# A change to a kernel

A Trainium2 kernel in raw Bass. Each change is traced through the code before it is run; then its result is given, and at the end why.

## The inputs

The reference program's inputs, by name, type and shape:

~~~text
x: float32 [32, 128, 128]
cond_256: float32 [32, 32]
L0_cond_Wq: float32 [128, 128]
L0_cond_Wk: float32 [128, 128]
L0_cond_Wv: float32 [128, 128]
L0_cond_Wo: float32 [128, 128]
L0_cond_g1w: float32 [128, 32]
L0_cond_g1b: float32 [128]
L0_cond_b1w: float32 [128, 32]
L0_cond_b1b: float32 [128]
L0_cond_g2w: float32 [128, 32]
L0_cond_g2b: float32 [128]
L0_cond_b2w: float32 [128, 32]
L0_cond_b2b: float32 [128]
L0_cond_gate_w: float32 [512, 128]
L0_cond_hid_w: float32 [512, 128]
L0_cond_out_w: float32 [128, 512]
~~~

## The kernel

This version passes the check below. Parts that the changes do not touch are left out, as marked.

~~~python
from contextlib import ExitStack
import concourse.bass as bass
from concourse import mybir
ALU = mybir.AluOpType
ACT = mybir.ActivationFunctionType
AX = mybir.AxisListType
F32 = mybir.dt.float32
F32R = mybir.dt.float32r
BF16 = mybir.dt.bfloat16
EPS = 1e-6
def bass_cond_transformer_block(
    nc: bass.Bass,
# ... lines 13 to 20 left out
):
    L, B, D = x.shape
    DT = cond.shape[0]
    H = 16
    DH = D // H
    HC = ffn_out_w.shape[1]
    NB = 4
    G = B // NB
    W = NB * L
    HALVES = 2
    HH = H // HALVES
    HQ = 4
    BEATS = 2 * NB
    BW = HALVES * HQ * L
    WIN = 2
    PB = NB // WIN
    PW = PB * L
    PIECES = WIN * HC
# ... lines 39 to 62 stand in the diff
    LAST = BEATS * (G - 1) + FINAL + WSTEP
    SPREAD = BEATS * G + RAW + 1 - FFN
    ctx = ExitStack()
    with ctx:
        def sb(name, shape, dt=F32):
            return ctx.enter_context(nc.sbuf_tensor(name, shape, dt))
        def bank(name, width=512):
            return ctx.enter_context(nc.psum_tensor(name, [128, width], F32))
        def sem(name):
            return ctx.enter_context(nc.semaphore(name))
# ... lines 73 to 76 left out
        ffn_in_s = sb("ffn_in_s", [D, 2, HC * 128])
        ffn_out_s = sb("ffn_out_s", [128, HC, D])
        qk_hi = sb("qk_hi", [D, 2, D], F32R)
        qk_lo = sb("qk_lo", [D, 2, D], F32R)
        ffn_hi = sb("ffn_hi", [D, 2, HC * 128], F32R)
        ffn_lo = sb("ffn_lo", [D, 2, HC * 128], F32R)
        mod = sb("mod", [D, 4, B])
# ... lines 84 to 90 stand in the diff
        ms1 = sb("ms1", [L, NB])
        inv1 = sb("inv1", [L, NB])
        xs1 = sb("xs1", [L, 2, NB, D])
# ... lines 94 to 108 stand in the diff
        o_s = sb("o_s", [L, D])
# ... lines 110 to 121 left out
        resid = sb("resid", [L, 2, NB, D])
# ... lines 123 to 130 stand in the diff
        s_modw, s_modb, s_attnw = sem("s_modw"), sem("s_modb"), sem("s_attnw")
        s_ffnin, s_ffnout = sem("s_ffnin"), sem("s_ffnout")
        s_stack = [sem(f"s_stack{u}") for u in range(NBUF)]
        s_shiftrow = [[sem(f"s_shiftrow{u}{b}") for b in range(NB)] for u in range(NBUF)]
        s_out = sem("s_out")
        s_ident0, s_ident, s_mhalf, s_nmax0, s_ones, s_table = (sem("s_ident0"), sem("s_ident"), sem("s_mhalf"),
                                                                sem("s_nmax0"), sem("s_ones"), sem("s_table"))
        s_zero = sem("s_zero")
        s_va0 = [sem(f"s_va0{u}") for u in range(VBUF)]
        s_onerows = [sem(f"s_onerows{u}") for u in range(NBUF)]
        s_zeroq, s_zerok = [sem(f"s_zeroq{u}") for u in range(NBUF)], [sem(f"s_zerok{u}") for u in range(NBUF)]
        s_modp, s_mod, s_whi, s_wlo = sem("s_modp"), sem("s_mod"), sem("s_whi"), sem("s_wlo")
        s_sq1 = sem("s_sq1")
# ... lines 144 to 152 stand in the diff
        s_ms2, s_inv2, s_xs2, s_xt2, s_xn2, s_hi2, s_lo2 = (sem("s_ms2"), sem("s_inv2"), sem("s_xs2"), sem("s_xt2"),
                                                            sem("s_xn2"), sem("s_hi2"), sem("s_lo2"))
        s_up, s_tanh, s_gated, s_h, s_y, s_resid, s_fin = (sem("s_up"), sem("s_tanh"), sem("s_gated"), sem("s_h"),
                                                           sem("s_y"), sem("s_resid"), sem("s_fin"))
        def buf(g):
            return g % NBUF
# ... lines 159 to 169 stand in the diff
            return slice((e * HQ + j) * L, (e * HQ + j + 1) * L)
        def due(T, first, n=1, every=1, since=0, floor=None):
            out = []
            for g in range(since, G):
                for i in range(n):
                    at = BEATS * g + first + every * i
# ... lines 176 to 203 stand in the diff
        @block.sync
        def _(sp):
            def stack_rows(g, dst, parts, part_of, part, ready):
# ... lines 207 to 246 stand in the diff
            sp.dma_start(x_s[:, W:2 * W], x_cols[:, W:2 * W]).then_inc(s_x[1], 16)
            sp.dma_start(attn_w_s[:], attn_w).then_inc(s_attnw, 16)
# ... lines 249 to 257 stand in the diff
                for g, half in due(T, MAXT, 2, HQ):
                    shift_rows(g, half)
                for g, _ in due(T, STACK, since=2):
                    stack(g)
            sp.wait_ge(s_out, 16 * WIN * G)
        @block.tensor
        def _(pe):
            def split_product(dst, w_hi, w_lo, v_hi, v_lo):
                pe.matmul(dst, w_hi, v_hi, start=True, stop=False)
                pe.matmul(dst, w_hi, v_lo, start=False, stop=False)
                return pe.matmul(dst, w_lo, v_hi, start=False, stop=True)
            def a_transpose(g, b, T=None):
                pe.wait_ge(s_xs1, g + 1)
                if T is not None:
                    if scores_in(T) is not None:
# ... lines 273 to 291 stand in the diff
                mm.then_inc(s_v, 1)
# ... lines 293 to 302 stand in the diff
                    half = slice(2 * n * L, 2 * (n + 1) * L)
                    pe.wait_ge(s_lo1, n + 1)
                    mm = split_product(key_dst(0)[:, half], qk_hi[:, 1, :], qk_lo[:, 1, :], xn1_hi[:, half],
                                       xn1_lo[:, half])
# ... lines 307 to 360 stand in the diff
                pe.wait_ge(s_exp, BEATS * g + t + 1)
# ... lines 362 to 368 stand in the diff
                        mm = pe.matmul(pv[VW * j:VW * j + VW, (t % 2) * L:(t % 2 + 1) * L],
                                       va[vbuf(g)][:, t // 2, at:at + VW], p_s[:, (BEATS * g + t) % PBUF, pair_cols(e, j)],
                                       start=(e == 0), stop=(e == HALVES - 1))
                mm.then_inc(s_pv, 1)
            def c_tr2(g, i):
# ... lines 374 to 379 stand in the diff
            def c_tro(g, i):
                pe.wait_ge(s_o, NB * g + i + 1)
                pe.transpose(tok[:, 2 * L:3 * L], o_s[:], ident[:]).then_inc(s_oTp, 1)
# ... lines 383 to 392 left out
            def d_gate_up(g, p):
                w, ch = divmod(p, HC)
                if g == 0 and p == 0:
                    pe.wait_ge(s_wlo, 2)
                if ch == 0:
                    pe.wait_ge(s_lo2, NB * g + PB * (w + 1))
                n = PIECES * g + p
                if 0 < n < SPREAD:
                    pe.wait_ge(s_h, n)
                elif SPREAD <= n < SPREAD + 2:
                    pe.wait_ge(s_max, BEATS * G)
                elif n >= SPREAD + 2:
                    pe.wait_ge(s_h, n - 2)
                cs = slice(ch * 128, ch * 128 + 128)
                hi, lo = (x[:, PB * w:PB * (w + 1), :].rearrange("d b l -> d (b l)") for x in (xn2_hi, xn2_lo))
                split_product(ffn_dst(n)[:, 0:PW], ffn_hi[:, 0, cs], ffn_lo[:, 0, cs], hi, lo)
                split_product(ffn_dst(n)[:, PW:2 * PW], ffn_hi[:, 1, cs], ffn_lo[:, 1, cs], hi, lo).then_inc(s_up, 1)
            def d_out(g, w, half):
# ... lines 411 to 418 stand in the diff
                        pe.wait_ge(s_fin, WIN * g + w)
                pe.wait_ge(s_h, PIECES * g + HC * w + 2 * half + 2)
                for ch in (2 * half, 2 * half + 1):
# ... lines 422 to 432 left out
            for b in range(NB):
                a_transpose(0, b)
            first_key()
# ... lines 436 to 474 stand in the diff
                    for g, half in due(T, OUT + WSTEP * w, 2):
                        d_out(g, w, half)
                for g, i in due(T, WO, NB, 2):
# ... lines 478 to 486 stand in the diff
                    a_key(g)
                for g, _ in due(T, QUERY, since=2):
                    a_query(g)
        @block.scalar
        def _(act):
# ... lines 492 to 497 left out
            def a_norm(g, b):
                act.wait_ge(s_xt1, NB * g + b + 1)
                if b == 0 and g >= 3:
                    act.wait_ge(s_v, g - 2)
                    act.wait_ge(s_lo1, 2 * (g - 2))
                act.activation(xn1[:, g % 3, b, :], xt1_dst(g, b), ACT.Identity,
                               scale=mod[:, 0, bass.ds(g * NB + b, 1)],
                               bias=mod[:, 1, bass.ds(g * NB + b, 1)]).then_inc(s_xn1, 1)
            def a_values(g):
                act.wait_ge(s_v, g + 1)
                if g < VBUF:
                    act.wait_ge(s_va0[g], 3)
                else:
                    act.wait_ge(s_pv, BEATS * (g - VBUF + 1))
                heads = va[vbuf(g)][:].rearrange("l b (e q) -> l (b e) q", e=HALVES)[:, :, 0:HH * VW]
                act.activation(heads.rearrange("l n (h v) -> l n h v", v=VW)[:, :, :, 0:DH],
                               proj[:].rearrange("l (n h d) -> l n h d", h=HH, d=DH), ACT.Copy).then_inc(s_va, 1)
            def a_high(g, ready, src, dst, done):
# ... lines 516 to 525 stand in the diff
                if n >= PBUF:
                    act.wait_ge(s_pv, n - PBUF + 1)
                act.activation(p_s[:, n % PBUF, :], score[:], ACT.Exp, scale=SCALE).then_inc(s_exp, 1)
# ... lines 529 to 553 left out
            def zero_fill(dst, done):
                act.activation(dst, zero[:].to_broadcast([128, dst.shape[1]]), ACT.Copy).then_inc(done, 1)
            def stack_high_queries():
                act.wait_ge(s_qhi, 1)
# ... lines 558 to 571 stand in the diff
                act.activation(mod[:, i, :], tok[:, i * B:(i + 1) * B], ACT.Identity,
                               bias=mod_b_s[:, i:i + 1]).then_inc(s_mod, 1)
            act.wait_ge(s_mod, 4)
# ... lines 575 to 597 stand in the diff
                for g, _ in due(T, QUERY + 1, since=2):
                    a_high(g, s_q, query_dst(g), qp, s_qhi)
                for g, t in due(T, 0, BEATS):
# ... lines 601 to 608 stand in the diff
                    d_tanh(g, p)
                for g, _ in due(T, MEAN, since=4):
                    a_mean(g)
                for g, i in due(T, XT2, NB, 2):
# ... lines 613 to 622 stand in the diff
        def _(dve):
# ... lines 624 to 630 left out
            def a_hi(g, n):
                dve.wait_ge(s_xn1, NB * g + 2 * n + 2)
                if n == 0 and g > 0:
                    dve.wait_ge(s_q, g)
# ... lines 635 to 648 stand in the diff
                                  inv1[:].unsqueeze(2).to_broadcast([L, NB, D]), ALU.mult).then_inc(s_xs1, 1)
            def lo_first(n):
                dve.wait_ge(s_hi1, n + 1)
                at = slice(2 * n * L, 2 * (n + 1) * L)
                dve.tensor_tensor(xn1_lo[:, at], xn1[:, 0, 2 * n:2 * n + 2, :].rearrange("d b l -> d (b l)"),
                                  xn1_hi[:, at].bitcast(F32), ALU.subtract).then_inc(s_lo1, 1)
            def b_max(g, t):
                dve.wait_ge(s_raw, BEATS * g + t + 1)
                if t == 0:
# ... lines 658 to 678 stand in the diff
                heads = tok[:, 0:2 * L].rearrange("l (q v) -> l q v", v=VW)
                dve.reciprocal(rden[:].rearrange("l (q e) -> l q e", e=HALVES),
                               heads[:, :, DEN:DEN + HALVES]).then_inc(s_rden, 1)
# ... lines 682 to 719 left out
            def d_final(g, w):
                dve.wait_ge(s_y, 2 * WIN * g + 2 * w + 2)
                dve.wait_ge(s_resid, WIN * g + w + 1)
                dve.tensor_tensor(x_s[:, window_cols(g, w)], out_dst(g, w)[:, 0:PB * D],
                                  resid[:, g % 2, PB * w:PB * (w + 1), :].rearrange("l b d -> l (b d)"),
# ... lines 725 to 732 stand in the diff
            scale_first(0)
            a_mean(1)
            dve.wait_ge(s_attnw, 16)
            dve.tensor_copy(qk_hi[:], attn_w_s[:, 0:2, :]).then_inc(s_whi, 1)
            for n in range(2):
# ... lines 738 to 758 stand in the diff
                for g, w in due(T, FINAL, WIN, WSTEP):
                    d_final(g, w)
                for g, i in due(T, X1, NB, 2):
                    c_x1(g, i)
# ... lines 763 to 782 stand in the diff
        def _(pool):
# ... lines 784 to 796 left out
            def a_lo(g, n):
                pool.wait_ge(s_hi1, 2 * g + n + 1)
                if n == 0 and g > 0:
                    pool.wait_ge(s_q, g)
# ... lines 801 to 812 stand in the diff
                if n > 0:
# ... lines 814 to 834 left out
            def zero_keys(u):
# ... lines 836 to 841 stand in the diff
                    heads = va[u][:, :, e * HH * VW:(e + 1) * HH * VW].rearrange("l b (h v) -> l b h v", v=VW)
                    pool.memset(heads[:, :, :, DEN + e:DEN + e + 1], 1.0).then_inc(s_va0[u], 1)
            pool.memset(mhalf[:], -0.5).then_inc(s_mhalf, 1)
            pool.memset(ident[:], 0.0).then_inc(s_ident0, 1)
# ... lines 846 to 854 left out
            a_inv(0)
# ... lines 856 to 876 stand in the diff
                    d_scale(g, i)
                for g, i in due(T, HI2, NB, 2):
# ... lines 879 to 889 stand in the diff
                    a_inv(g)
                for g, _ in due(T, SCALE1, since=4):
                    a_scale(g)
def kernel(x, cond_256, L0_cond_Wq, L0_cond_Wk, L0_cond_Wv, L0_cond_Wo, L0_cond_g1w, L0_cond_g1b, L0_cond_b1w,
           L0_cond_b1b, L0_cond_g2w, L0_cond_g2b, L0_cond_b2w, L0_cond_b2b, L0_cond_gate_w, L0_cond_hid_w,
           L0_cond_out_w):
    import numpy as np
    import concourse.bacc as bacc
    from concourse.bass_utils import run_bass_kernel_spmd
# ... lines 899 to 906 stand in the diff
    arrays = {
        "x": x.transpose(1, 0, 2),
# ... lines 909 to 915 stand in the diff
    arrays = {f"in_{n}": np.ascontiguousarray(a) for n, a in arrays.items()}
    nc = bacc.Bacc("TRN2", target_bir_lowering=False, num_devices=1)
    aps = [nc.dram_tensor(n, a.shape, mybir.dt.from_np(a.dtype), kind="ExternalInput").ap() for n, a in arrays.items()]
    batch, length, _ = x.shape
# ... lines 920 to 923 left out
~~~

## The check

Each version is built for the chip and then run in the instruction-level simulator with its race detector on. The run must end, and the outputs must be finite and agree with the reference within bounds. A version can fail by a data race, a semaphore race, a deadlock, NaN or inf, wrong values, a read of memory that it has not written, or a refusal by the build. The simulator fills memory that was never written with NaN and refuses most reads of bytes that still belong to an earlier tile.

## Change 1, to the kernel above

~~~diff
--- before.py
+++ after.py
@@ -39,24 +39,27 @@
     VW = 32
     VROW = HH * VW + DH
     DEN = HALVES * DH
-    PARTS = 3
-    Q_PART = [0, 0, 0, 1, 1, 2]
-    K_PART = [0, 1, 2, 0, 1, 0]
+    PARTS = 2
+    TILES = 4
+    TROWS = 32
+    STRIDE = 4
+    Q_PART = [0, 0, 1]
+    K_PART = [0, 1, 0]
     NBUF = 3
     VBUF = 2
     PBUF = 3
     MB = NB // 2
     MROWS = H * MB
-    HALF_ROWS = 64
-    RAW_ROWS = 62
+    RAW_ROWS = TROWS - 1
     SHIFT = RAW_ROWS
     STK = 16 * 2 * len(Q_PART)
     SCALE = float(DH) ** -0.5
     assert D == 128 and L == 128 and W == 512 and B % (2 * NB) == 0 and H * DH == D and HC == 4
     MEAN, INV1, SCALE1, XT1, HI1 = -30, -28, -26, -23, -15
-    VALUE, KEY, QUERY = -2, -14, -13
+    VALUE, KEY, QUERY = -7, -14, -13
     STACK = -12
-    RAW, MAXT = -7, -3
+    RAW, MAXT = -5, -2
+    APART = 3
     PV = 1
     OT, TR2, NORM, TRO, WO, X1, INV2, XT2, HI2, RESID = 2, 2, 2, 3, 3, 4, 5, 6, 7, 6
     FFN, OUT, FINAL, WSTEP = 10, 15, 17, HC + 1
@@ -84,7 +87,7 @@
         ident = sb("ident", [128, 128])
         mhalf = sb("mhalf", [128, NB])
         zero = sb("zero", [128, 1])
-        ones = sb("ones", [H * NB, L], BF16)
+        ones = sb("ones", [H * NB, L])
         x_s = sb("x_s", [L, B * D])
         sqx = sb("sqx", [L, NB, D])
         sq1 = sb("sq1", [L, NB])
@@ -94,15 +97,14 @@
         xn1 = sb("xn1", [D, 3, NB, L])
         xn1_hi = sb("xn1_hi", [D, W], F32R)
         xn1_lo = sb("xn1_lo", [D, W], F32R)
-        qp = sb("qp", [D, 2, PARTS, W], BF16)
-        kp = sb("kp", [D, 2, PARTS, W], BF16)
-        q_rest = sb("q_rest", [D, W])
-        k_rest = sb("k_rest", [D, W])
-        qs = [sb(f"qs{u}", [128, HH, W], BF16) for u in range(NBUF)]
-        ks = [sb(f"ks{u}", [128, HH, W], BF16) for u in range(NBUF)]
+        qp = sb("qp", [D, 2, PARTS, W], F32R)
+        kp = sb("kp", [D, 2, PARTS, W], F32R)
+        qs = [sb(f"qs{u}", [128, HQ, W], F32R) for u in range(NBUF)]
+        ks = [sb(f"ks{u}", [128, HQ, W], F32R) for u in range(NBUF)]
         va = [sb(f"va{u}", [L, NB, HALVES * VROW]) for u in range(VBUF)]
         nmax = [sb(f"nmax{u}", [L, 2 * 128]) for u in range(2)]
-        shift = sb("shift", [MROWS, 2, 2, L], BF16)
+        shift = sb("shift", [MROWS, 2, L], F32R)
+        shift_first = sb("shift_first", [H, MB, L], F32R)
         p_s = sb("p_s", [L, PBUF, BW])
         ot_s = sb("ot_s", [128, 2, 2 * L])
         rden = sb("rden", [L, H])
@@ -123,8 +125,8 @@
         score = bank("score", BW)
         raw = bank("raw", BW)
         pv = bank("pv")
-        tok = bank("tok")
-        ffn = bank("ffn")
+        aux = bank("aux", 1024)
+        ffn, tok = aux[:, 0:512], aux[:, 512:1024]
         proj = bank("proj")
         s_x = [sem("s_xin0"), sem("s_xin1")]
         s_xrest = sem("s_xrest")
@@ -144,9 +146,10 @@
         s_ms1, s_inv1, s_xs1, s_xt1, s_xn1, s_hi1, s_lo1 = (sem("s_ms1"), sem("s_inv1"), sem("s_xs1"), sem("s_xt1"),
                                                             sem("s_xn1"), sem("s_hi1"), sem("s_lo1"))
         s_v, s_va = sem("s_v"), sem("s_va")
-        s_q, s_qhi, s_qrest, s_qmid, s_qlo = sem("s_q"), sem("s_qhi"), sem("s_qrest"), sem("s_qmid"), sem("s_qlo")
-        s_k, s_khi, s_krest, s_kmid, s_klo = sem("s_k"), sem("s_khi"), sem("s_krest"), sem("s_kmid"), sem("s_klo")
-        s_raw, s_max, s_maxT, s_shi, s_slo = sem("s_raw"), sem("s_max"), sem("s_maxT"), sem("s_shi"), sem("s_slo")
+        s_q, s_qhi, s_qlo = sem("s_q"), sem("s_qhi"), sem("s_qlo")
+        s_k, s_khi, s_klo = sem("s_k"), sem("s_khi"), sem("s_klo")
+        s_raw, s_max, s_maxT, s_shift = sem("s_raw"), sem("s_max"), sem("s_maxT"), sem("s_shift")
+        s_maxT0, s_shift0 = sem("s_maxT0"), sem("s_shift0")
         s_score, s_exp, s_pv, s_ot, s_tr2, s_rden = (sem("s_score"), sem("s_exp"), sem("s_pv"), sem("s_ot"),
                                                      sem("s_tr2"), sem("s_rden"))
         s_o, s_oTp, s_oT, s_wo, s_x1 = sem("s_o"), sem("s_oTp"), sem("s_oT"), sem("s_wo"), sem("s_x1")
@@ -159,11 +162,12 @@
         def stacked(g):
             return STK * (g // NBUF + 1)
         def shifted(g):
-            return 32 * (g // NBUF + 1)
+            return 16 * (g // NBUF + 1)
         def vbuf(g):
             return g % VBUF
-        def tile_rows(e, n):
-            return slice(HALF_ROWS * e, HALF_ROWS * e + n)
+        def tile_rows(e, t, n):
+            at = TROWS * (2 * (t % 2) + e)
+            return slice(at, at + n)
         def batch_cols(t):
             return slice((t // 2) * L, (t // 2) * L + L)
         def pair_cols(e, j):
@@ -176,28 +180,26 @@
                     if T == (at if floor is None else max(at, floor)):
                         out.append((g, i))
             return out
-        def early(g):
-            return g == 2
         def xt1_dst(g, b):
             if g < 2:
                 return (score[:, 0:L], score[:, 512:512 + L], raw[:, 0:L], raw[:, 512:512 + L])[b]
-            return (tok, ffn)[b % 2][:, 0:L] if early(g) else score[:, (b % 2) * 512:(b % 2) * 512 + L]
+            return score[:, (b % 2) * 512:(b % 2) * 512 + L]
         def raw_dst(g, t):
-            return score if g == 0 and t % 2 and t < HQ else raw
+            return (raw, score, aux, raw, aux, raw, aux, raw)[t] if g == 0 else raw
+        def raw_free(g, t):
+            return BEATS * g + t if g > 0 else (0, 0, 0, 1, 3, 4, 5, 6)[t]
+        def first_maxT(b):
+            return score[0:H, 256:256 + L] if b == 0 else pv[0:H, 3 * L:4 * L]
         def key_dst(g):
-            return pv if g == 1 else proj
+            return pv[:] if g == 1 else proj[:]
         def query_dst(g):
-            return (ffn, tok, proj)[min(g, 2)]
+            return ffn if g == 0 else proj[:]
         def ffn_dst(n):
-            return ffn[:] if n < SPREAD else (raw[:, 0:512], raw[:, 512:1024], ffn[:])[(n - SPREAD) % 3]
+            return ffn if n < SPREAD else (raw[:, 0:512], raw[:, 512:1024], ffn)[(n - SPREAD) % 3]
         def out_dst(g, w):
             return score[:, 0:512] if g == G - 1 and w == WIN - 1 else proj[:]
         def scores_in(T):
             return T if 0 <= T < BEATS * G else None
-        def raws_in(T):
-            if T < 2:
-                return [(0, BEATS - 2 + T)]
-            return due(T, RAW, BEATS)
         def window_cols(g, w):
             return bass.ds(g * W + w * PB * D, PB * D)
         block = ctx.enter_context(nc.Block())
@@ -207,40 +209,37 @@
                 sp.wait_ge(ready, g + 1)
                 for r in range(len(part_of)):
                     if part_of[r] == part:
-                        sp.dma_start(dst[buf(g)][r::DH, :, :].rearrange("p h w -> p (h w)"),
-                                     parts[:, g % 2, part, :]).then_inc(s_stack[buf(g)], 16)
+                        sp.dma_start(dst[buf(g)][r::STRIDE, :, :].rearrange("p j w -> p (j w)").bitcast(F32),
+                                     parts[:, g % 2, part, :].bitcast(F32)).then_inc(s_stack[buf(g)], 16)
             def shift_rows(g, half):
+                sp.wait_ge(s_shift, 2 * g + half if g > 0 else half)
                 for b in range(MB):
-                    for i, ready in enumerate((s_shi, s_slo)):
-                        sp.wait_ge(ready, 2 * g + half + 1)
-                        sp.dma_start(qs[buf(g)][SHIFT + i::HALF_ROWS, :, (MB * half + b) * L:(MB * half + b + 1) * L],
-                                     shift[H * b:H * (b + 1), half, i, :]).then_inc(
-                                         s_shiftrow[buf(g)][MB * half + b], 16)
+                    sp.dma_start(qs[buf(g)][SHIFT::TROWS, :, (MB * half + b) * L:(MB * half + b + 1) * L].bitcast(F32),
+                                 shift[H * b:H * (b + 1), half, :].bitcast(F32)).then_inc(
+                                     s_shiftrow[buf(g)][MB * half + b], 16)
+            def first_shift_rows(b):
+                sp.wait_ge(s_shift0, b + 1)
+                sp.dma_start(qs[0][SHIFT::TROWS, :, b * L:(b + 1) * L].bitcast(F32),
+                             shift_first[:, b, :].bitcast(F32)).then_inc(s_shiftrow[0][b], 16)
             def store(g, w):
                 sp.wait_ge(s_fin, WIN * g + w + 1)
                 sp.dma_start(out.rearrange("l b d -> l (b d)")[:, window_cols(g, w)],
                              x_s[:, window_cols(g, w)]).then_inc(s_out, 16)
+            def one_rows(g):
+                sp.wait_ge(s_zeroq[g], 1)
+                sp.wait_ge(s_zerok[g], 1)
+                sp.wait_ge(s_ones, 1)
+                sp.dma_start(ks[g][SHIFT::TROWS, :, :].rearrange("p j w -> p (j w)").bitcast(F32),
+                             ones[:]).then_inc(s_onerows[g], 16)
             def stack(g):
                 if g >= NBUF:
                     sp.wait_ge(s_score, BEATS * (g - NBUF + 1))
                 else:
-                    sp.wait_ge(s_zeroq[g], 1)
-                    sp.wait_ge(s_zerok[g], 1)
-                    sp.wait_ge(s_ones, 1)
-                    for i in range(2):
-                        sp.dma_start(ks[g][SHIFT + i::HALF_ROWS, :, :].rearrange("p h w -> p (h w)"),
-                                     ones[:]).then_inc(s_onerows[g], 16)
+                    one_rows(g)
                 stack_rows(g, ks, kp, K_PART, 0, s_khi)
-                if g == 0:
-                    stack_rows(g, ks, kp, K_PART, 1, s_kmid)
-                    stack_rows(g, ks, kp, K_PART, 2, s_klo)
-                    stack_rows(g, qs, qp, Q_PART, 1, s_qmid)
-                else:
-                    stack_rows(g, qs, qp, Q_PART, 0, s_qhi)
-                    stack_rows(g, ks, kp, K_PART, 1, s_kmid)
-                    stack_rows(g, ks, kp, K_PART, 2, s_klo)
-                    stack_rows(g, qs, qp, Q_PART, 1, s_qmid)
-                stack_rows(g, qs, qp, Q_PART, 2, s_qlo)
+                stack_rows(g, ks, kp, K_PART, 1, s_klo)
+                stack_rows(g, qs, qp, Q_PART, 0, s_qhi)
+                stack_rows(g, qs, qp, Q_PART, 1, s_qlo)
             x_cols = x.rearrange("l b d -> l (b d)")
             sp.dma_start(x_s[:, 0:W], x_cols[:, 0:W]).then_inc(s_x[0], 16)
             sp.dma_start(mod_b_s[:], mod_b).then_inc(s_modb, 16)
@@ -249,9 +248,17 @@
             sp.dma_start(ffn_in_s[:], ffn_in_w).then_inc(s_ffnin, 16)
             sp.dma_start(ffn_out_s[:], ffn_out_w).then_inc(s_ffnout, 16)
             sp.dma_start(x_s[:, 2 * W:], x_cols[:, 2 * W:]).then_inc(s_xrest, 16)
-            stack(0)
-            stack(1)
-            shift_rows(0, 0)
+            one_rows(0)
+            one_rows(1)
+            stack_rows(0, ks, kp, K_PART, 0, s_khi)
+            stack_rows(0, ks, kp, K_PART, 1, s_klo)
+            stack_rows(0, qs, qp, Q_PART, 1, s_qlo)
+            stack_rows(1, ks, kp, K_PART, 0, s_khi)
+            first_shift_rows(0)
+            stack_rows(1, ks, kp, K_PART, 1, s_klo)
+            stack_rows(1, qs, qp, Q_PART, 0, s_qhi)
+            stack_rows(1, qs, qp, Q_PART, 1, s_qlo)
+            first_shift_rows(1)
             for T in range(LAST + 1):
                 for g, w in due(T, FINAL, WIN, WSTEP):
                     store(g, w)
@@ -273,19 +280,21 @@
                         pe.wait_ge(s_exp, T + 1)
                 elif g == 1:
                     pe.wait_ge(s_xn1, b + 1)
-                elif early(g):
-                    pe.wait_ge(s_xn1, NB * g + max(b - 1, 0))
-                    pe.wait_ge(s_qrest, 2)
+                elif g == 2:
+                    if b < 2:
+                        pe.wait_ge(s_max, 2)
+                    else:
+                        pe.wait_ge(s_xn1, NB * g + b - 1)
                 pe.transpose(xt1_dst(g, b), xs1[:, g % 2, b, :], ident[:]).then_inc(s_xt1, 1)
             def a_values(g):
                 pe.wait_ge(s_xn1, NB * (g + 1))
                 if g == 0:
                     pe.wait_ge(s_attnw, 16)
-                    pe.wait_ge(s_krest, 1)
+                    pe.wait_ge(s_klo, 1)
                 else:
-                    pe.wait_ge(s_qrest, min(g + 2, G))
+                    pe.wait_ge(s_qlo, g + 1)
                 if g >= 3:
-                    pe.wait_ge(s_fin, WIN * (g - 3) + 2)
+                    pe.wait_ge(s_fin, WIN * (g - 3) + 1)
                 for b in range(NB):
                     mm = pe.matmul(proj[:, b * L:(b + 1) * L], xn1[:, g % 3, b, :], attn_w_s[:, 2, :],
                                    start=True, stop=True)
@@ -293,10 +302,8 @@
             def a_key(g):
                 pe.wait_ge(s_lo1, 2 * (g + 1))
                 if g > 1:
-                    pe.wait_ge(s_va, g - 1)
-                if g > 3:
-                    pe.wait_ge(s_fin, WIN * (g - 4) + 1)
-                split_product(key_dst(g)[:], qk_hi[:, 1, :], qk_lo[:, 1, :], xn1_hi[:], xn1_lo[:]).then_inc(s_k, 1)
+                    pe.wait_ge(s_va, g)
+                split_product(key_dst(g), qk_hi[:, 1, :], qk_lo[:, 1, :], xn1_hi[:], xn1_lo[:]).then_inc(s_k, 1)
             def first_key():
                 pe.wait_ge(s_wlo, 1)
                 for n in range(2):
@@ -307,54 +314,84 @@
                 mm.then_inc(s_k, 1)
             def a_query(g):
                 if g == 1:
-                    pe.wait_ge(s_mod, 4)
+                    pe.wait_ge(s_va, 1)
                 elif g > 1:
-                    pe.wait_ge(s_krest, g + 1)
-                split_product(query_dst(g)[:], qk_hi[:, 0, :], qk_lo[:, 0, :], xn1_hi[:], xn1_lo[:]).then_inc(s_q, 1)
-            def b_raw(g, t):
+                    pe.wait_ge(s_klo, g + 1)
+                split_product(query_dst(g), qk_hi[:, 0, :], qk_lo[:, 0, :], xn1_hi[:], xn1_lo[:]).then_inc(s_q, 1)
+            def raw_ready(g, t):
                 if t == 0:
                     pe.wait_ge(s_stack[buf(g)], stacked(g))
-                if g == 0:
+                    if g < NBUF:
+                        pe.wait_ge(s_onerows[g], 16)
+                if g == 0 and t == 0:
+                    pe.wait_ge(s_xn1, 2 * NB)
+                if g == 0 and t == 2:
+                    pe.wait_ge(s_qlo, 1)
+                if raw_free(g, t) > 0:
+                    pe.wait_ge(s_max, raw_free(g, t))
+            def raw_pair(g, t, e, j):
+                return pe.matmul(raw_dst(g, t)[:, pair_cols(e, j)],
+                                 qs[buf(g)][tile_rows(e, t, RAW_ROWS), j, batch_cols(t)],
+                                 ks[buf(g)][tile_rows(e, t, RAW_ROWS), j, batch_cols(t)], start=True, stop=True)
+            def score_ready(g, t):
+                if g == 0 and t < HQ:
+                    if t % 2 == 0:
+                        pe.wait_ge(s_shiftrow[0][t // 2], 16)
                     if t == 0:
-                        pe.wait_ge(s_xn1, 2 * NB)
-                    if t > HQ:
-                        pe.wait_ge(s_max, t)
-                    elif t >= 2:
-                        pe.wait_ge(s_max, t - 1)
-                else:
-                    pe.wait_ge(s_max, BEATS * g + t)
-                for j in range(HQ):
-                    for e in range(HALVES):
-                        h8 = HQ * (t % 2) + j
-                        mm = pe.matmul(raw_dst(g, t)[:, pair_cols(e, j)],
-                                       qs[buf(g)][tile_rows(e, RAW_ROWS), h8, batch_cols(t)],
-                                       ks[buf(g)][tile_rows(e, RAW_ROWS), h8, batch_cols(t)], start=True, stop=True)
-                mm.then_inc(s_raw, 1)
-            def b_maxT(g, half):
-                pe.wait_ge(s_max, BEATS * g + HQ * (half + 1))
-                if g == 0 and half == 0:
-                    pe.wait_ge(s_nmax0, 2)
-                    pe.wait_ge(s_krest, 2)
-                pe.transpose(pv[:, 3 * L:4 * L], nmax[g % 2][:, half * 128:half * 128 + 128],
-                             ident[:]).then_inc(s_maxT, 1)
-            def c_score(g, t):
-                if t % 2 == 0:
+                        pe.wait_ge(s_max, 2)
+                        pe.wait_ge(s_shift0, 1)
+                        pe.wait_ge(s_xn1, 3 * NB)
+                elif t % 2 == 0:
                     pe.wait_ge(s_shiftrow[buf(g)][t // 2], shifted(g))
-                if t == 0 and g < NBUF:
-                    pe.wait_ge(s_onerows[g], 32)
-                if g == 0 and t == 0:
-                    pe.wait_ge(s_max, HQ)
                 for f, b in due(BEATS * g + t - 1, XT1, NB, 2, since=3):
                     pe.wait_ge(s_xn1, NB * f + b + 1)
                 if BEATS * g + t > 0:
                     pe.wait_ge(s_exp, BEATS * g + t)
+            def score_pair(g, t, e, j):
+                return pe.matmul(score[:, pair_cols(e, j)],
+                                 ks[buf(g)][tile_rows(e, t, TROWS), j, batch_cols(t)],
+                                 qs[buf(g)][tile_rows(e, t, TROWS), j, batch_cols(t)], start=True, stop=True)
+            def b_raw(g, t):
+                raw_ready(g, t)
                 for j in range(HQ):
                     for e in range(HALVES):
-                        h8 = HQ * (t % 2) + j
-                        mm = pe.matmul(score[:, pair_cols(e, j)],
-                                       ks[buf(g)][tile_rows(e, HALF_ROWS), h8, batch_cols(t)],
-                                       qs[buf(g)][tile_rows(e, HALF_ROWS), h8, batch_cols(t)], start=True, stop=True)
+                        mm = raw_pair(g, t, e, j)
+                mm.then_inc(s_raw, 1)
+            def b_raw_two(g, t):
+                raw_ready(g, t)
+                raw_ready(g, t + 1)
+                for j in range(HQ):
+                    for e in range(HALVES):
+                        first = raw_pair(g, t, e, j)
+                        if j == HQ - 1 and e == HALVES - 1:
+                            first.then_inc(s_raw, 1)
+                        second = raw_pair(g, t + 1, e, j)
+                second.then_inc(s_raw, 1)
+            def c_score(g, t):
+                score_ready(g, t)
+                for j in range(HQ):
+                    for e in range(HALVES):
+                        mm = score_pair(g, t, e, j)
                 mm.then_inc(s_score, 1)
+            def c_score_and_raw(g, t, f, r):
+                score_ready(g, t)
+                raw_ready(f, r)
+                for j in range(HQ):
+                    for e in range(HALVES):
+                        mm = score_pair(g, t, e, j)
+                        if j == HQ - 1 and e == HALVES - 1:
+                            mm.then_inc(s_score, 1)
+                        nn = raw_pair(f, r, e, j)
+                nn.then_inc(s_raw, 1)
+            def b_maxT(g, half):
+                pe.wait_ge(s_max, BEATS * g + HQ * (half + 1))
+                pe.transpose(pv[:, 3 * L:4 * L], nmax[g % 2][:, half * 128:half * 128 + 128],
+                             ident[:]).then_inc(s_maxT, 1)
+            def b_first_maxT(b):
+                pe.wait_ge(s_max, 2 * (b + 1))
+                if b == 1:
+                    pe.wait_ge(s_klo, 2)
+                pe.transpose(first_maxT(b), nmax[0][:, H * b:H * (b + 1)], ident[:]).then_inc(s_maxT0, 1)
             def c_pv(g, t, T):
                 if t == 0:
                     pe.wait_ge(s_va, g + 1)
@@ -362,7 +399,7 @@
                 for f, i in due(T - 1, XT2, NB, 2):
                     pe.wait_ge(s_xn2, NB * f + i + 1)
                 for f, half in due(T - 1, MAXT, 2, HQ):
-                    pe.wait_ge(s_slo, 2 * f + half + 1)
+                    pe.wait_ge(s_shift, 2 * f + half)
                 for e in range(HALVES):
                     for j in range(HQ):
                         at = e * HH * VW + (HQ * (t % 2) + j) * VW
@@ -374,6 +411,8 @@
                 pe.wait_ge(s_ot, NB * g + i + 1)
                 if NB * g + i > 0:
                     pe.wait_ge(s_x1, NB * g + i)
+                else:
+                    pe.wait_ge(s_max, BEATS - 1)
                 for r in range(2):
                     mm = pe.transpose(tok[:, r * L:(r + 1) * L], ot_s[:, i % 2, r * L:(r + 1) * L], ident[:])
                 mm.then_inc(s_tr2, 1)
@@ -411,8 +450,8 @@
                 if g == 0 and w == 0 and half == 0:
                     pe.wait_ge(s_ffnout, 16)
                 if half == 0:
-                    pe.wait_ge(s_qrest, min(g + 4 + w, G))
-                    pe.wait_ge(s_va, min(g + 3, G))
+                    pe.wait_ge(s_qlo, min(g + 4 + w, G))
+                    pe.wait_ge(s_va, min(g + 3 + w, G))
                     if g == G - 1 and w == WIN - 1:
                         pe.wait_ge(s_exp, BEATS * G)
                     elif g + w > 0:
@@ -436,39 +475,32 @@
             a_query(0)
             for b in range(NB):
                 a_transpose(1, b)
+            a_values(0)
+            b_raw_two(0, 0)
             a_key(1)
+            b_raw_two(0, 2)
+            b_first_maxT(0)
+            for b in range(NB):
+                a_transpose(2, b)
             a_query(1)
-            b_raw(0, 0)
-            b_raw(0, 1)
-            b_raw(0, 2)
-            b_raw(0, 3)
-            b_raw(0, 4)
-            b_maxT(0, 0)
-            a_transpose(2, 0)
-            a_transpose(2, 1)
-            b_raw(0, 5)
-            a_transpose(2, 2)
-            a_transpose(2, 3)
             for T in range(LAST + 1):
                 for g, t in due(T, 0, BEATS):
-                    c_score(g, t)
-                for g, i in due(T - 1, TR2, NB, 2):
-                    if T - 1 < FFN:
-                        c_tr2(g, i)
+                    if T >= APART and due(T, RAW, BEATS):
+                        c_score_and_raw(g, t, *due(T, RAW, BEATS)[0])
+                    else:
+                        c_score(g, t)
                 if T == 0:
-                    a_values(0)
-                for g, t in raws_in(T):
-                    b_raw(g, t)
+                    b_first_maxT(1)
+                    b_raw_two(0, HQ)
                 for g, t in due(T, PV, BEATS):
                     c_pv(g, t, T)
+                if 0 < T < APART:
+                    for g, t in due(T, RAW, BEATS):
+                        b_raw(g, t)
                 for g, i in due(T, TRO, NB, 2):
                     c_tro(g, i)
                 for g, p in due(T, FFN, PIECES):
                     d_gate_up(g, p)
-                for g, half in due(T, MAXT, 2, HQ):
-                    b_maxT(g, half)
-                if T == 1:
-                    b_raw(1, 0)
                 for g, b in due(T, XT1, NB, 2, since=3):
                     a_transpose(g, b, T)
                 for w in range(WIN):
@@ -478,9 +510,10 @@
                     c_wo(g, i)
                 for g, i in due(T, XT2, NB, 2):
                     d_xt2(g, i, T)
+                for g, half in due(T, MAXT, 2, HQ):
+                    b_maxT(g, half)
                 for g, i in due(T, TR2, NB, 2):
-                    if T >= FFN:
-                        c_tr2(g, i)
+                    c_tr2(g, i)
                 for g, _ in due(T, VALUE, since=1):
                     a_values(g)
                 for g, _ in due(T, KEY, since=2):
@@ -516,10 +549,7 @@
                 act.wait_ge(ready, g + 1)
                 if g > 1:
                     act.wait_ge(s_stack[buf(g - 2)], stacked(g - 2))
-                act.activation(dst[:, g % 2, 0, :], src[:], ACT.Copy).then_inc(done, 1)
-            def a_middle(g, ready, rest, dst, done):
-                act.wait_ge(ready, g + 1)
-                act.activation(dst[:, g % 2, 1, :], rest[:], ACT.Copy).then_inc(done, 1)
+                act.activation(dst[:, g % 2, 0, :], src, ACT.Copy).then_inc(done, 1)
             def c_exp(g, t):
                 n = BEATS * g + t
                 act.wait_ge(s_score, n + 1)
@@ -558,14 +588,14 @@
                 act.wait_ge(s_zeroq[0], 1)
                 for r in range(len(Q_PART)):
                     if Q_PART[r] == 0:
-                        act.dma_start(qs[0][r::DH, :, :].rearrange("p h w -> p (h w)"),
-                                      qp[:, 0, 0, :]).then_inc(s_stack[0], 16)
+                        act.dma_start(qs[0][r::STRIDE, :, :].rearrange("p j w -> p (j w)").bitcast(F32),
+                                      qp[:, 0, 0, :].bitcast(F32)).then_inc(s_stack[0], 16)
             act.dma_start(mod_w_s[:], mod_w).then_inc(s_modw, 16)
             act.dma_start(cond_s[:], cond).then_inc(s_modw, 16)
             act.wait_ge(s_mhalf, 1)
             act.activation(th[:, 0, 0:NB], mhalf[:], ACT.Exp).then_inc(s_table, 1)
             act.wait_ge(s_zero, 1)
-            zero_fill(qs[1][:].rearrange("d h w -> d (h w)").bitcast(F32), s_zeroq[1])
+            zero_fill(qs[1][:].rearrange("d j w -> d (j w)"), s_zeroq[1])
             act.wait_ge(s_modp, 1)
             act.wait_ge(s_modb, 16)
             for i in range(4):
@@ -575,23 +605,18 @@
             for b in range(NB):
                 a_norm(0, b)
             a_high(0, s_k, key_dst(0), kp, s_khi)
-            a_middle(0, s_krest, k_rest, kp, s_kmid)
             a_high(0, s_q, query_dst(0), qp, s_qhi)
-            a_norm(1, 0)
-            a_norm(1, 1)
-            a_middle(0, s_qrest, q_rest, qp, s_qmid)
-            a_norm(1, 2)
-            a_norm(1, 3)
             stack_high_queries()
-            a_high(1, s_k, key_dst(1), kp, s_khi)
-            a_high(1, s_q, query_dst(1), qp, s_qhi)
-            a_middle(1, s_krest, k_rest, kp, s_kmid)
+            for b in range(NB):
+                a_norm(1, b)
+            a_values(0)
             a_mean(2)
             zero_fill(va[1][:].rearrange("l b v -> l (b v)"), s_va0[1])
-            a_middle(1, s_qrest, q_rest, qp, s_qmid)
+            a_high(1, s_k, key_dst(1), kp, s_khi)
             a_mean(3)
             for b in range(NB):
                 a_norm(2, b)
+            a_high(1, s_q, query_dst(1), qp, s_qhi)
             for T in range(LAST + 1):
                 for g, _ in due(T, KEY + 1, since=2):
                     a_high(g, s_k, key_dst(g), kp, s_khi)
@@ -601,8 +626,6 @@
                     c_exp(g, t)
                 for g, i in due(T, OT, NB, 2):
                     c_ot(g, i)
-                for g, _ in due(T, KEY + 1, since=2):
-                    a_middle(g, s_krest, k_rest, kp, s_kmid)
                 for g, i in due(T, TRO, NB, 2):
                     c_oT(g, i)
                 for g, p in due(T, FFN, PIECES):
@@ -613,10 +636,6 @@
                     d_norm(g, i)
                 for g, b in due(T, XT1, NB, 2, since=3):
                     a_norm(g, b)
-                for g, _ in due(T, QUERY + 1, since=2):
-                    a_middle(g, s_qrest, q_rest, qp, s_qmid)
-                if T == 0:
-                    a_values(0)
                 for g, _ in due(T, VALUE, since=1):
                     a_values(g)
         @block.vector
@@ -635,14 +654,10 @@
                     dve.wait_ge(s_lo1, 2 * g)
                 dve.tensor_copy(xn1_hi[:, 2 * n * L:2 * (n + 1) * L],
                                 xn1[:, g % 3, 2 * n:2 * n + 2, :].rearrange("d b l -> d (b l)")).then_inc(s_hi1, 1)
-            def a_rest(g, src, parts, rest, high, lowest, done):
+            def a_low(g, src, parts, high, done):
                 dve.wait_ge(high, g + 1)
-                if g > 0:
-                    dve.wait_ge(lowest, g)
-                dve.tensor_tensor(rest[:], src[:], parts[:, g % 2, 0, :], ALU.subtract).then_inc(done, 1)
-            def lowest_first(rest, parts, mid, done):
-                dve.wait_ge(mid, 1)
-                dve.tensor_tensor(parts[:, 0, 2, :], rest[:], parts[:, 0, 1, :], ALU.subtract).then_inc(done, 1)
+                dve.tensor_tensor(parts[:, g % 2, 1, :], src, parts[:, g % 2, 0, :].bitcast(F32),
+                                  ALU.subtract).then_inc(done, 1)
             def scale_first(g):
                 dve.wait_ge(s_inv1, g + 1)
                 dve.tensor_tensor(xs1[:, g], x_s[:, g * W:(g + 1) * W].rearrange("l (b d) -> l b d", b=NB),
@@ -658,21 +673,21 @@
                     if g == 0:
                         dve.wait_ge(s_nmax0, 2)
                     if g >= 2:
-                        dve.wait_ge(s_maxT, 2 * (g - 1))
+                        dve.wait_ge(s_maxT, 2 * (g - 1) - 1)
                 at = 128 * (t // HQ) + H * (t // 2 % MB)
-                heads = nmax[g % 2][:, at:at + H].rearrange("l (e q j) -> l e q j", e=HALVES, q=2)
-                dve.tensor_reduce(heads[:, :, t % 2, :],
+                heads = nmax[g % 2][:, at:at + H].rearrange("l (q e j) -> l q e j", e=HALVES, q=2)
+                dve.tensor_reduce(heads[:, t % 2, :, :],
                                   raw_dst(g, t)[:].rearrange("l (e j m) -> l e j m", e=HALVES, j=HQ),
                                   AX.X, ALU.max, negate=True).then_inc(s_max, 1)
             def b_shift(g, half):
-                dve.wait_ge(s_maxT, 2 * g + half + 1)
+                dve.wait_ge(s_maxT, 2 * g + half)
                 if g > 0:
                     for b in range(MB):
                         dve.wait_ge(s_shiftrow[buf(g - 1)][MB * half + b], shifted(g - 1))
-                dve.tensor_copy(shift[:, half, 0, :], pv[0:MROWS, 3 * L:4 * L]).then_inc(s_shi, 1)
-                dve.wait_ge(s_shi, 2 * g + half + 1)
-                dve.tensor_tensor(shift[:, half, 1, :], pv[0:MROWS, 3 * L:4 * L], shift[:, half, 0, :],
-                                  ALU.subtract).then_inc(s_slo, 1)
+                dve.tensor_copy(shift[:, half, :], pv[0:MROWS, 3 * L:4 * L]).then_inc(s_shift, 1)
+            def b_first_shift(b):
+                dve.wait_ge(s_maxT0, b + 1)
+                dve.tensor_copy(shift_first[:, b, :], first_maxT(b)).then_inc(s_shift0, 1)
             def c_norm(g, i):
                 n = NB * g + i
                 dve.wait_ge(s_tr2, n + 1)
@@ -725,8 +740,6 @@
                                   ALU.add).then_inc(s_fin, 1)
             def zero_queries(u):
                 dve.memset(qs[u][:].bitcast(F32), 0.0).then_inc(s_zeroq[u], 1)
-            def zero_values(u):
-                dve.memset(va[u][:], 0.0).then_inc(s_va0[u], 1)
             dve.memset(ones[:], 1.0).then_inc(s_ones, 1)
             zero_queries(0)
             a_mean(0)
@@ -738,21 +751,22 @@
                 a_hi(0, n)
                 lo_first(n)
             scale_first(1)
-            a_rest(0, key_dst(0), kp, k_rest, s_khi, s_klo, s_krest)
-            a_rest(0, query_dst(0), qp, q_rest, s_qhi, s_qlo, s_qrest)
+            a_low(0, key_dst(0), kp, s_khi, s_klo)
+            a_low(0, query_dst(0), qp, s_qhi, s_qlo)
             a_hi(1, 0)
-            lowest_first(q_rest, qp, s_qmid, s_qlo)
             a_hi(1, 1)
             dve.wait_ge(s_ffnin, 16)
             dve.tensor_copy(ffn_hi[:], ffn_in_s[:]).then_inc(s_whi, 1)
-            zero_values(0)
-            a_rest(1, key_dst(1), kp, k_rest, s_khi, s_klo, s_krest)
             b_max(0, 0)
             b_max(0, 1)
-            a_rest(1, query_dst(1), qp, q_rest, s_qhi, s_qlo, s_qrest)
+            a_low(1, key_dst(1), kp, s_khi, s_klo)
+            b_first_shift(0)
             b_max(0, 2)
             b_max(0, 3)
-            b_shift(0, 0)
+            a_low(1, query_dst(1), qp, s_qhi, s_qlo)
+            a_hi(2, 0)
+            a_hi(2, 1)
+            b_first_shift(1)
             b_max(0, 4)
             b_max(0, 5)
             for T in range(LAST + 1):
@@ -763,20 +777,19 @@
                 for g, i in due(T, HI2, NB, 2):
                     d_hi(g, i)
                 for g, _ in due(T, QUERY + 1, since=2):
-                    a_rest(g, query_dst(g), qp, q_rest, s_qhi, s_qlo, s_qrest)
+                    a_low(g, query_dst(g), qp, s_qhi, s_qlo)
                 for g, _ in due(T, KEY + 1, since=2):
-                    a_rest(g, key_dst(g), kp, k_rest, s_khi, s_klo, s_krest)
-                for g, t in raws_in(T):
-                    b_max(g, t)
+                    a_low(g, key_dst(g), kp, s_khi, s_klo)
+                if T > 0:
+                    for g, t in due(T, RAW, BEATS):
+                        b_max(g, t)
                 for g, half in due(T, MAXT, 2, HQ):
                     b_shift(g, half)
-                if T == 1:
-                    b_max(1, 0)
                 for g, p in due(T, FFN, PIECES):
                     d_hidden(g, p)
                 for g, i in due(T, NORM, NB, 2):
                     c_norm(g, i)
-                for g, _ in due(T, HI1, since=2):
+                for g, _ in due(T, HI1, since=3):
                     a_hi(g, 0)
                     a_hi(g, 1)
         @block.gpsimd
@@ -801,12 +814,6 @@
                 at = slice(2 * n * L, 2 * (n + 1) * L)
                 pool.tensor_tensor(xn1_lo[:, at], xn1[:, g % 3, 2 * n:2 * n + 2, :].rearrange("d b l -> d (b l)"),
                                    xn1_hi[:, at].bitcast(F32), ALU.subtract).then_inc(s_lo1, 1)
-            def a_lowest(g, rest, parts, mid, done):
-                pool.wait_ge(mid, g + 1)
-                if g > 1:
-                    pool.wait_ge(s_stack[buf(g - 2)], stacked(g - 2))
-                pool.tensor_tensor(parts[:, g % 2, 2, :], rest[:], parts[:, g % 2, 1, :],
-                                   ALU.subtract).then_inc(done, 1)
             def d_inv(g, i):
                 n = NB * g + i
                 pool.wait_ge(s_ms2, n + 1)
@@ -836,6 +843,8 @@
                 pool.memset(ks[u][:].bitcast(F32), 0.0).then_inc(s_zerok[u], 1)
             def zero_queries(u):
                 pool.memset(qs[u][:].bitcast(F32), 0.0).then_inc(s_zeroq[u], 1)
+            def zero_values(u):
+                pool.memset(va[u][:], 0.0).then_inc(s_va0[u], 1)
             def surround_values(u):
                 pool.wait_ge(s_va0[u], 1)
                 for e in range(HALVES):
@@ -856,21 +865,21 @@
             pool.wait_ge(s_whi, 1)
             pool.tensor_tensor(qk_lo[:], attn_w_s[:, 0:2, :], qk_hi[:].bitcast(F32), ALU.subtract).then_inc(s_wlo, 1)
             a_inv(1)
-            a_lowest(0, k_rest, kp, s_kmid, s_klo)
+            zero_values(0)
+            surround_values(0)
             a_lo(1, 0)
             a_lo(1, 1)
-            pool.wait_ge(s_whi, 2)
-            pool.tensor_tensor(ffn_lo[:], ffn_in_s[:], ffn_hi[:].bitcast(F32), ALU.subtract).then_inc(s_wlo, 1)
-            a_lowest(1, k_rest, kp, s_kmid, s_klo)
             a_inv(2)
             a_scale(2)
-            a_lowest(1, q_rest, qp, s_qmid, s_qlo)
-            surround_values(0)
             a_inv(3)
+            a_lo(2, 0)
+            a_lo(2, 1)
             a_scale(3)
             zero_queries(2)
             zero_keys(2)
             surround_values(1)
+            pool.wait_ge(s_whi, 2)
+            pool.tensor_tensor(ffn_lo[:], ffn_in_s[:], ffn_hi[:].bitcast(F32), ALU.subtract).then_inc(s_wlo, 1)
             for T in range(LAST + 1):
                 for g, i in due(T, INV2, NB, 2):
                     d_inv(g, i)
@@ -879,11 +888,7 @@
                     d_lo(g, i)
                 for g, w in due(T, RESID, WIN, HC):
                     d_resid(g, w)
-                for g, _ in due(T, KEY + 1, since=2):
-                    a_lowest(g, k_rest, kp, s_kmid, s_klo)
-                for g, _ in due(T, QUERY + 1, since=2):
-                    a_lowest(g, q_rest, qp, s_qmid, s_qlo)
-                for g, _ in due(T, HI1, since=2):
+                for g, _ in due(T, HI1, since=3):
                     a_lo(g, 0)
                     a_lo(g, 1)
                 for g, _ in due(T, INV1, since=4):
@@ -899,8 +904,8 @@
     heads, dim = 16, 128
     x, cond = np.asarray(x), np.asarray(cond_256)
     wq, wk, wv, wo = (np.asarray(w) for w in (L0_cond_Wq, L0_cond_Wk, L0_cond_Wv, L0_cond_Wo))
-    def half_dim_head(w):
-        return w.reshape(2, heads // 2, dim // heads, dim).transpose(0, 2, 1, 3).reshape(dim, dim)
+    def tile_dim_slot(w):
+        return w.reshape(2, 2, heads // 4, dim // heads, dim).transpose(1, 0, 3, 2, 4).reshape(dim, dim)
     def pair_rows(w):
         return w.reshape(2, 2, heads // 4, dim // heads, dim).transpose(1, 2, 0, 3, 4).reshape(dim, dim)
     hid = np.asarray(L0_cond_gate_w).shape[0]
@@ -909,7 +914,7 @@
         "cond": cond.T,
         "mod_w": np.stack([np.asarray(w).T for w in (L0_cond_g1w, L0_cond_b1w, L0_cond_g2w, L0_cond_b2w)], axis=1),
         "mod_b": np.stack([np.asarray(b) for b in (L0_cond_g1b, L0_cond_b1b, L0_cond_g2b, L0_cond_b2b)], axis=1),
-        "attn_w": np.stack([half_dim_head(wq).T, half_dim_head(wk).T, wv.T, pair_rows(wo.T)], axis=1),
+        "attn_w": np.stack([tile_dim_slot(wq).T, tile_dim_slot(wk).T, wv.T, pair_rows(wo.T)], axis=1),
         "ffn_in_w": np.stack([np.asarray(L0_cond_gate_w).T, np.asarray(L0_cond_hid_w).T], axis=1),
         "ffn_out_w": np.asarray(L0_cond_out_w).T.reshape(hid // 128, 128, dim).transpose(1, 0, 2),
     }
~~~

### Trace

1. The diff, hunk by hunk.
- Constants: `PARTS=2`, `TROWS=32`, `STRIDE=4`, `SHIFT=31`, `STK=96`, `VALUE=-7`, `RAW=-5`, `MAXT=-2`.
- `ones` becomes fp32; `qp`, `kp`, `qs`, `ks`, `shift` become F32R; `shift_first` is new.
- PSUM: `ffn` and `tok` become halves of `aux`.
- Semaphores: rest, mid, `s_shi`, `s_slo` removed; `s_shift`, `s_maxT0`, `s_shift0` added; `shifted` = 16 per use.
- `tile_rows` has four row tiles; `xt1_dst(2,b)` moves to `score`; `raw_dst`, `raw_free`, `first_maxT` are new or changed.
- SP: new strides, `one_rows`, `first_shift_rows`, new prologue.
- PE: new waits on `proj`, paired raw and score matmuls, `b_first_maxT`, `b_maxT` moved behind `d_xt2`.
- ACT, DVE, Pool: `a_low`, `b_first_shift`, reordered prologues, `zero_values` moves to Pool.
- Host: `tile_dim_slot`.

2. Space and operands. PSUM: score 2 + raw 2 + pv 1 + aux 2 + proj 1 = 8 banks, exactly the limit. `qs`/`ks` stay at 4·512·4 = 8 KiB; `qp`/`kp` grow by 2 KiB each while the two 2 KiB rest buffers go. The Trainium skill, "DMA: Bandwidth & Descriptors", says a float32r destination casts and casts belong to the GpSimd queue; the SP and ACT DMAs bitcast both sides to F32 (`ones` is F32 already), so none casts. Row tiles start at 0, 32, 64, 96, matching for both operands. On float32r operands filled through an F32 view, the Trainium skill does not say.

3. Do the DMA shapes and layouts agree? `dst[r::4]` is 32 × 2048 = 65536 elements; the source is 128 × 512 = 65536. `ks[31::32]` is 4 × 2048 = 8192 = `ones` 64 × 128. A shift row is 4 × 4 × 128 = 16 × 128. The host order is (q, e, d, j), tile = 2q+e as in `tile_rows`, and `nmax` is "(q e j)". Rows 4d+0..2 hold parts, row 31 the shift, and other rows 4d+3 stay zero. The layouts match.

4. Semaphore counts. Group 0 stack: keys 2+1, ACT queries 2, SP query 1, so 6 × 16 = 96 = `stacked(0)`. `s_onerows` gets 16 and is awaited at 16. `due(T, MAXT, 2, HQ)`: (0,0) falls at T=-2 and never runs; (0,1) at T=2 gives `s_maxT`=1, (1,0) at T=6 gives 2, so the count is 2g+half, as `b_shift`, `shift_rows` and `c_pv` wait. `b_max` at g=2 waits 1, which is (0,1), the last reader of `nmax[0]`. `s_va0[0]` gets the memset plus two from `surround_values`, 3 in all. Each printed wait has its value.

5. Raw destinations for g=0. t=0 raw and t=1 score follow `s_xn1 >= 8`. t=2 aux follows `s_qlo >= 1` (query 0 in `ffn` read out). t=3 raw waits `s_max` 1; t=4 aux 3; t=5 raw 4; t=6 aux 5; t=7 raw 6; (1,0) 8. Each value is the `b_max` of the previous tenant. `c_tr2(0,0)` waits `s_max >= 7` before writing `tok`. Within a beat, bank e takes a single row tile. These reuses are closed.

6. `proj` with `VALUE=-7`. `a_values(g)` at 8g-7 = 8(g-3)+17 follows `d_final(g-3,0)` through `s_fin >= 2(g-3)+1`. `a_key(g)` at 8g-14 waits `s_va >= g`, the copy of group g-1. `d_out(0,1)` at T=20 waits `s_qlo >= 5` (query 4, T=19) and `s_va >= 4` (values 3, T=17). `a_query(1)` waits `s_va >= 1`. The chain on this bank holds.

7. Deadlock in the prologue? `a_key(1)` needs `s_lo1` 4, from Pool after DVE `a_hi(1,·)`, which needs `s_xn1` 8 and `s_q` 1, both earlier. `c_score(0,0)` needs `first_shift_rows(0)`, behind `s_khi` 2 and `s_shift0` 1, both reachable. `b_first_maxT(1)` needs `s_max` 4 and `s_klo` 2, which precede `b_first_shift(1)` on DVE. No cycle among the printed lines; the waits of `a_scale`, `a_inv` and `a_mean` are left out.

8. Is bank 0 of `score` shared safely around `first_maxT(0)`? PE order: `b_first_maxT(0)` writes `score[0:16, 256:384]` and raises `s_maxT0`. The next PE instruction, `a_transpose(2,0)`, writes `score[:, 0:128]` after only `s_xs1 >= 3` and `pe.wait_ge(s_max, 2)`. DVE `b_first_shift(0)` reads `score[0:16, 256:384]` after `s_maxT0 >= 1`. It stands after `b_max(0,1)`, so `s_max >= 2` does not cover it. The only PE wait on `s_shift0` is in `score_ready(0,0)`, later. `s_xs1` 3 comes from Pool's `a_scale(2)`; no printed Pool line names `s_shift0`. Columns 0:128 and 256:384 both lie in the first 512, and partitions 0..15 lie in quadrant 0, which the transpose writes. The Trainium skill, "PSUM — Partial Sum Buffer", says two engines on one bank and quadrant collide even at disjoint columns, reads against reads included. The PE write and the DVE read are released by the same event. ACT's `a_norm(2,0)` reads that bank too, with `s_xt1` as its only wait. This is an unordered bank conflict.

9. `first_maxT(1)` in `pv`. DVE `b_first_shift(1)` reads `pv[0:16, 384:512]`. `c_pv(0,0)` at T=1 writes `pv[0:32, 0:128]`; `due(0, MAXT, 2, HQ)` is empty, so it has no shift wait. The preceding PE waits reach `s_max` 4 and `s_exp` 1; `s_max` 5, which would follow the read, is awaited only in `b_raw(0,6)`, after `c_pv`. Nothing printed orders the pair; a second conflict of the same kind.

10. `b_maxT` now runs on even beats. At T=2 it writes `pv[:, 384:512]` after `s_max >= 8` alone, in the beat where `c_ot(0,0)` evacuates the results of `c_pv`. `d_xt2` first falls at T=6, and `c_tr2` with its `s_ot` wait comes after `b_maxT`. The body of `c_ot` is left out, so this remains a possible third case.

11. Values. Dropping lo·lo mirrors `split_product`; a rounded shift applies to numerator and denominator alike, since both come from the same `p_s`. No error source is visible in the printed lines.

12. Weighing. Shapes, counts and space close. A refusal over the float32r operands is not established by any printed line. The missing order in step 8 exists on every schedule and is met first, in the prologue; step 9 follows at T=1 and step 10 possibly at T=2. The forecast is a data race, a PSUM bank conflict on bank 0 of `score` between `a_transpose(2,0)` and `b_first_shift(0)`.

Verdict before the run: it fails with a data race (chance of passing: 17 in 100).

### Result

The version failed with a data race.

~~~text
PsumBankConflict: PSUM bank conflict (core 0): DVE READ(score) and the earlier PE WRITE(score) both use PSUM bank 0, partitions 0-31, and nothing orders them: the earlier instruction is PE instruction #62 and engine DVE is only synchronized with PE instructions through #61.
Prior Instruction I-328 :  PE Matmult wait:S[s_max]>=2 out=[dt.float32@score_set:[[1024, 128], [1, 128]]] in=[dt.float32@ident_set:[[128, 128], [1, 128]], dt.float32@xs1_set:[[1024, 128], [1, 128]]] start_tensor_calc=True stop_tensor_calc=True is_transpose=True tile_size=(128, 128) tile_position=(0, 0)  update:S[s_xt1]++1
Current Instruction I-4277 : DVE TensorCopy wait:S[s_maxT0]>=1 out=[dt.float32r@shift_first_set:[[256, 16], [1, 128]]] in=[dt.float32@score_set+256:[[1024, 16], [1, 128]]]  update:S[s_shift0]++1
~~~

## Trying a fix

Step 8 found it: PE #62, the `s_max>=2` transpose raising `s_xt1`, is `a_transpose(2,0)`; I-4277 is `b_first_shift(0)`. The transpose must await `s_shift0` 1. Step 9's pair needs `s_shift0` 2; `b_maxT` must follow step 10's `c_ot` and, likely, `d_norm`.

~~~diff
--- before.py
+++ after.py
@@ -284,4 +284,5 @@
                     if b < 2:
                         pe.wait_ge(s_max, 2)
+                        pe.wait_ge(s_shift0, 1)
                     else:
                         pe.wait_ge(s_xn1, NB * g + b - 1)
@@ -384,5 +385,9 @@
                         nn = raw_pair(f, r, e, j)
                 nn.then_inc(s_raw, 1)
-            def b_maxT(g, half):
+            def b_maxT(g, half, T):
+                for f, i in due(T, OT, NB, 2):
+                    pe.wait_ge(s_ot, NB * f + i + 1)
+                for f, i in due(T, XT2, NB, 2):
+                    pe.wait_ge(s_xn2, NB * f + i + 1)
                 pe.wait_ge(s_max, BEATS * g + HQ * (half + 1))
                 pe.transpose(pv[:, 3 * L:4 * L], nmax[g % 2][:, half * 128:half * 128 + 128],
@@ -396,4 +401,6 @@
                 if t == 0:
                     pe.wait_ge(s_va, g + 1)
+                    if g == 0:
+                        pe.wait_ge(s_shift0, 2)
                 pe.wait_ge(s_exp, BEATS * g + t + 1)
                 for f, i in due(T - 1, XT2, NB, 2):
@@ -512,5 +519,5 @@
                     d_xt2(g, i, T)
                 for g, half in due(T, MAXT, 2, HQ):
-                    b_maxT(g, half)
+                    b_maxT(g, half, T)
                 for g, i in due(T, TR2, NB, 2):
                     c_tr2(g, i)
~~~

The waits on `s_shift0` put both first-shift reads before the next PE write of their bank. Those on `s_ot` and `s_xn2` put the same beat's ACT reads of `pv` before `b_maxT`. Every producer needs only PE work issued earlier, so no cycle appears; no count or space changes. What remains is the left-out bodies of `c_ot`, `d_norm` and `d_xt2`, and a later fault or value error that the first stop hid. Chance of passing: 77 in 100.

The patched version passed the check.

The run confirms that the message's pair is now ordered; the patched version was not run on a chip. The wait in `c_pv` and those in `b_maxT` were not tested alone, and the latter partly guess at the left-out bodies of `c_ot` and `d_norm`. The patch cures the fault and keeps the change whole. The `s_shift0` wait before `a_transpose(2, 1)` is redundant.

## Why change 1 failed

The deciding rule comes from the Trainium skill, "PSUM — Partial Sum Buffer": two engines must be ordered per bank and 32-partition quadrant, even at disjoint columns. Before the change, `early(g)` sent the transposes of group 2 to `tok` and `ffn`, and the first maxima went to `pv`, so the two never shared a bank.

By that page, a chip raises `PSUM_COLLISION` when the two overlap and the reader mostly gets wrong data, here the shift rows (not run).

The trace in hindsight. Step 8 decided it and named the pair of the message. Its sentence that the same event releases the write and the read is false: the transpose waits for `s_xs1` and `s_max`, the read for `s_maxT0`, and no wait orders the two.

The result settles the doubt of steps 2 and 12: the build accepted the float32r operands and the 8 banks.

Step 9's second conflict was not run on its own, since the first stop came before it; the printed lines give that pair no order, and the patched version supplies it in `c_pv`. Step 10 rested on the left-out body of `c_ot` and stays unproven, though the patched version orders that case as well. Steps 7 and 8 rested partly on the left-out waits of `a_scale`; the message shows that they give this pair no order.

To carry over. When a change parks a small PE result in spare columns of a PSUM bank, list the PE writes and the other engines' reads and writes of that bank and quadrant, and check that each is ordered, directly or through a chain of waits, against the copy that reads the result out. Disjoint columns give no protection.
